# A change to a kernel

A Trainium2 kernel in raw Bass. Each change is traced through the code before it is run; then its result is given, and at the end why.

## The inputs

From the reference program:

~~~python
kernel_name = 'mk_metaformer_d1_conv_nchw256_r4_8d0fac'
~~~

The reference program's inputs, by name, type and shape:

~~~text
x: float32 [4, 64, 16, 16]
L0_conv_w_off: float32 [27, 64, 3, 3]
L0_conv_b_off: float32 [27]
L0_conv_w_dcn: float32 [64, 64, 3, 3]
L0_ffn_Wg: float32 [64, 8]
L0_ffn_bg: float32 [8]
L0_ffn_W1: float32 [8, 64, 256]
L0_ffn_b1: float32 [8, 256]
L0_ffn_W2: float32 [8, 256, 64]
L0_ffn_b2: float32 [8, 64]
~~~

## The kernel

This version passes the check below. Parts that the changes do not touch are left out, as marked.

~~~python
from contextlib import ExitStack
import concourse.bass as bass
from concourse import mybir
F32 = mybir.dt.float32
F32R = mybir.dt.float32r
I32 = mybir.dt.int32
U32 = mybir.dt.uint32
ACT = mybir.ActivationFunctionType
ALU = mybir.AluOpType
P = 128
NB, C, H, W = 4, 64, 16, 16
HW = H * W
NT = HW // P
KS = 3
TAPS = KS * KS
OM = 3 * TAPS
O = 64
E, HID = 8, 256
HC = HID // P
PAIRS = E // 2
ST = HW // P
RPT = P // W
HP, WP = H + 2, W + 2
GROUP = 3
# ... lines 25 to 58 stand in the diff
        def sb(name, shape, dt=F32):
            return ctx.enter_context(nc.sbuf_tensor(name, shape, dt))
        def ps(name):
            return ctx.enter_context(nc.psum_tensor(name, [P, 512], F32))
        def sem(name):
            return ctx.enter_context(nc.semaphore(name))
        xt = sb("xt", [P, NB * NT, C])
        xc = sb("xc", [C, NB, HW])
        woff_raw = sb("woff_raw", [P, TAPS, OM])
        wdcn_raw = sb("wdcn_raw", [P, TAPS, O])
        w1_raw = sb("w1_raw", [P, E, HID])
        wg_raw = sb("wg_raw", [P, E])
        boff_bc = sb("boff_bc", [P, OM])
        bg_bc = sb("bg_bc", [P, E])
# ... lines 73 to 76 left out
        wdcn_hi = sb("wdcn_hi", [P, TAPS, O], F32R)
        wdcn_lo = sb("wdcn_lo", [P, TAPS, O], F32R)
        w1_hi = sb("w1_hi", [P, E, HID], F32R)
        w1_lo = sb("w1_lo", [P, E, HID], F32R)
        wg_hl = sb("wg_hl", [P, 2 * E], F32R)
        ident = sb("ident", [P, P])
        fold = sb("fold", [P, O])
        sel_f = sb("sel_f", [2 * E, PAIRS, 2, O])
        sel = sb("sel", [2 * E, PAIRS, 2 * O], F32R)
        grid = sb("grid", [P, W])
        eight = sb("eight", [P, E])
# ... lines 88 to 94 left out
        base = sb("base", [P, NT, OM])
        st1 = sb("st1", [P, NB * NT, 6])
        mv1 = sb("mv1", [P, NB * NT, 2])
        ve1 = sb("ve1", [P, NB * NT])
        rs1 = sb("rs1", [P, NB * NT])
        xn1 = sb("xn1", [P, NB * NT, C])
# ... lines 101 to 107 left out
        mask = sb("mask", [P, 2, NT, TAPS])
# ... lines 109 to 116 left out
        c1 = sb("c1", [O, 2, HW])
        c2 = sb("c2", [O, 2, HW])
        t1 = sb("t1", [O, NB, HW])
        st2 = sb("st2", [P, NT, 6])
        mv2 = sb("mv2", [P, 2, NT, 2])
        ve2 = sb("ve2", [P, 2, NT])
        rs2 = sb("rs2", [P, 2, NT])
        xn2 = sb("xn2", [P, NT, C])
        xn2_hl = sb("xn2_hl", [P, NT, 2 * C], F32R)
        x2s = sb("x2s", [P, 2, HW], F32R)
        lg_sb = sb("lg_sb", [2 * E, HW])
        lg_a = sb("lg_a", [P, NT, E])
        logit = sb("logit", [P, NT, E])
        top = sb("top", [P, NT, 8])
        topi = sb("topi", [P, NT, 8], U32)
        topf = sb("topf", [P, NT, 2])
        diff = sb("diff", [P, NT])
        tanh_d = sb("tanh_d", [P, NT])
        pw = sb("pw", [P, NT, 2])
        onehot = sb("onehot", [P, NT, 2, E])
        gated = sb("gated", [P, NT, 2, E])
        wd = sb("wd", [P, NT, E])
        wd_hl = sb("wd_hl", [P, NT, 2 * E], F32R)
# ... lines 140 to 146 stand in the diff
        bank_o = ps("bank_o")
        bank_p = ps("bank_p")
        bank_c = ps("bank_c")
        bank_h = [ps("bank_h0"), ps("bank_h1")]
        bank_y = ps("bank_y")
        V0_BANKS = [bank_c, bank_y, bank_o, bank_h[1]]
        ld_xt0, ld_xt1, ld_xc, ld_woff, ld_wdcn = (sem(n) for n in ("ld_xt0", "ld_xt1", "ld_xc", "ld_woff", "ld_wdcn"))
        ld_w1, ld_w2, ld_wg, ld_boff, ld_bias = (sem(n) for n in ("ld_w1", "ld_w2", "ld_wg", "ld_boff", "ld_bias"))
        pool_const = sem("pool_const")
        base_ready, woff_ready, wdcn_ready, wg_ready, w1_ready, fold_ready, sel_ready = (
            sem(n) for n in ("base_ready", "woff_ready", "wdcn_ready", "wg_ready", "w1_ready", "fold_ready", "sel_ready"))
        dve_chain, act_chain, pool_chain = sem("dve_chain"), sem("act_chain"), sem("pool_chain")
        var1, rstd1, xn1_ready, xn1T, xpad_ready, xflat_ready = (
            sem(n) for n in ("var1", "rstd1", "xn1_ready", "xn1T", "xpad_ready", "xflat_ready"))
        om_done, om_saved, omT, pos_ready, tanh_done, dist_ready, hats_ready, haty_ready = (
            sem(n) for n in ("om_done", "om_saved", "omT", "pos_ready", "tanh_done", "dist_ready", "hats_ready", "haty_ready"))
        v_done, v_hi, v_lo = sem("v_done"), sem("v_hi"), sem("v_lo")
        at_dve, at_pool = sem("at_dve"), sem("at_pool")
# ... lines 165 to 172 stand in the diff
        CONSTS = 8
        block = ctx.enter_context(nc.Block())
        @block.sync
        def _(sp):
            sp.dma_start(xt[:, 0:NT, :], x_tok[:, 0:NT, :]).then_inc(ld_xt0, 16)
            sp.dma_start(xt[:, NT:, :], x_tok[:, NT:, :]).then_inc(ld_xt1, 16)
            sp.dma_start(boff_bc[:, :], b_off.partition_broadcast(P)).then_inc(ld_boff, 16)
            for half in range(2):
                sp.dma_start(wdcn_raw[half * C:(half + 1) * C, :, :], w_dcn).then_inc(ld_wdcn, 16)
            sp.dma_start(xc[:, :, :], x_ch).then_inc(ld_xc, 16)
# ... lines 183 to 195 left out
        def _(pool):
            pool.memset(ident[:, :], 0.0).then_inc(pool_const, 1)
            pool.wait_ge(pool_const, 1)
            pool.affine_select(out=ident[:, :], in_=ident[:, :], compare_op=ALU.not_equal, fill=1.0, base=0,
                               pattern=[[-1, P]], channel_multiplier=1).then_inc(pool_const, 1)
            pool.memset(power[:, :], -0.5).then_inc(pool_const, 1)
            pool.iota(pidx[:, :], pattern=[[0, 1]], base=0, channel_multiplier=1).then_inc(pool_const, 1)
            pool.iota(grid[:, :], pattern=[[1, W]], base=0, channel_multiplier=0,
                      allow_small_or_imprecise_dtypes=True).then_inc(pool_const, 1)
            pool.iota(tapyx[:, 0:TAPS], pattern=[[1, KS], [0, KS]], base=-1, channel_multiplier=0,
                      allow_small_or_imprecise_dtypes=True).then_inc(pool_const, 1)
            pool.iota(tapyx[:, TAPS:], pattern=[[0, KS], [1, KS]], base=-1, channel_multiplier=0,
                      allow_small_or_imprecise_dtypes=True).then_inc(pool_const, 1)
            pool.memset(xpad[:, :, :, :].bitcast(F32), 0.0).then_inc(pool_const, 1)
            def rstd(var, src, dst, n, ready):
                pool.wait_ge(var, n)
# ... lines 212 to 228 stand in the diff
                    pool.wait_ge(haty_ready, b + 1)
                if u >= AT_RING:
                    pool.wait_ge(tap_T, GROUP * (u - AT_RING + 1))
                ks = slice(g * GROUP, (g + 1) * GROUP)
                pool.tensor_tensor(
                    at[:, u % AT_RING, 1, :, :].rearrange("p k (y x) -> p k y x", x=W),
                    haty[:, b % 2, 1, ks, :].unsqueeze(3).broadcast_to([P, GROUP, H, W]),
# ... lines 236 to 257 stand in the diff
                        elif b > 0:
                            pool.wait_ge(fold_done, b)
                        prev = tmp[:, 0, :] if j == 1 else ya[:, j - 2, :]
                        pool.tensor_tensor(ya[:, j - 1, :], prev, tmp[:, j, :], ALU.add).then_inc(ya_ready, 1)
        @block.scalar
        def _(act):
            for half in range(2):
                act.dma_start(woff_raw[half * C:(half + 1) * C, :, :], w_off).then_inc(ld_woff, 16)
            act.wait_ge(pool_const, 3)
            act.activation(tanh_d[:, 0:1], power[:, 0:1], ACT.Tanh).then_inc(act_chain, 1)
            chain = [1]
            def chained(ins):
                chain[0] += 1
                ins.then_inc(act_chain, 1)
                act.wait_ge(act_chain, chain[0])
# ... lines 273 to 278 left out
            def save_offsets(b):
                act.wait_ge(om_done, b + 1)
                act.activation(om_sb[:, b % 2, :], bank_p[0:2 * OM, 0:HW], ACT.Copy).then_inc(om_saved, 1)
            def hat_steps(b):
                act.wait_ge(pos_ready, b + 1)
                act.activation(tanh_m[:, b % 2, :, :], pos[:, b % 2, :, 2 * TAPS:], ACT.Tanh, scale=0.5).then_inc(tanh_done, 1)
                act.wait_ge(dist_ready, b + 1)
                chained(act.activation(adist[:, :, :, :], dist[:, :, :, :], ACT.Abs))
                act.activation(hats[:, b % 2, :, :, :], adist[:, :, :, :], ACT.Relu, bias=1.0, scale=-1.0).then_inc(hats_ready, 1)
            def value_hi(b, piece):
                st, k0, n = V_PIECES[piece]
                bank = V0_BANKS[piece] if b == 0 else bank_p
                act.wait_ge(v_done, len(V_PIECES) * b + piece + 1)
                act.activation(v_hl[:, b, st, k0:k0 + n, 0:O], bank[:, 0:n * O].rearrange("p (k o) -> p k o", o=O),
                               ACT.Copy).then_inc(v_hi, 1)
            pad_image(0, bank_p, 0)
            save_offsets(0)
            hat_steps(0)
            for piece in range(len(V_PIECES)):
                value_hi(0, piece)
            pad_image(1, bank_h[0], 0)
            pad_image(2, bank_h[0], HW)
            pad_image(3, bank_h[1], 0)
            for slot in range(LAST_SLOT + 1):
                if slot < SLOTS:
                    act.wait_ge(tap_T, slot + 1)
                    if slot >= A_RING:
# ... lines 306 to 339 stand in the diff
                        act.activation(spread[:, b % 2, 2 * half:2 * half + 2, :].rearrange("p j t -> p (j t)"),
                                       bank_c[:, :], ACT.Copy).then_inc(spread_ready, 1)
                for b, i in ffn_steps(slot):
                    n = STEPS * b + i
                    act.wait_ge(h_done, n + 1)
                    if n == 0:
                        act.wait_ge(ld_bias, 48)
                    if n >= H_RING:
                        act.wait_ge(y_done, n - H_RING + 1)
                    act.activation(hid[:, n % H_RING, :], bank_h[n % 2][:, 0:HW], ACT.Gelu, bias=b1_col[:, i:i + 1]).then_inc(h_ready, 1)
        @block.vector
        def _(dve):
            chain = [0]
            def chained(ins):
                chain[0] += 1
                ins.then_inc(dve_chain, 1)
                dve.wait_ge(dve_chain, chain[0])
            def norm_stats(tiles, ready):
                for t in tiles:
                    last = dve.bn_stats(st1[:, t, :], xt[:, t, :])
                chained(last)
                for t in tiles:
                    last = dve.bn_aggr(mv1[:, t, :], st1[:, t, :])
                chained(last)
                a, z = tiles[0], tiles[-1] + 1
# ... lines 365 to 374 stand in the diff
            def make_base():
                dve.wait_ge(pool_const, 7)
                dve.tensor_scalar(prow_i[:, :], pidx[:, :], 4, None, ALU.arith_shift_right)
# ... lines 378 to 384 stand in the diff
                    dve.tensor_scalar(base[:, j, 0:TAPS], tapyx[:, 0:TAPS], float(j * RPT), None, ALU.add)
# ... lines 386 to 391 stand in the diff
                dve.wait_ge(omT, b + 1)
                chained(dve.tensor_tensor(pos_a[:, :, :], bank_p[:, 0:NT * 2 * OM].rearrange("p (j m) -> p j m", j=NT)[:, :, 0:OM],
                                          base[:, :, :], ALU.add))
                dve.tensor_tensor(pos[:, b % 2, :, :], bank_p[:, 0:NT * 2 * OM].rearrange("p (j m) -> p j m", j=NT)[:, :, OM:],
                                  pos_a[:, :, :], ALU.add).then_inc(pos_ready, 1)
                dve.wait_ge(pos_ready, b + 1)
                if b > 0:
                    dve.wait_ge(hats_ready, b)
                dve.tensor_tensor(dist[:, :, :, :],
                                  pos[:, b % 2, :, 0:2 * TAPS].unsqueeze(3).broadcast_to([P, NT, 2 * TAPS, W]),
                                  grid[:, :].unsqueeze(1).unsqueeze(1).broadcast_to([P, NT, 2 * TAPS, W]),
                                  ALU.subtract).then_inc(dist_ready, 1)
            def masked_hats(b):
                dve.wait_ge(tanh_done, b + 1)
                chained(dve.tensor_scalar(mask[:, b % 2, :, :], tanh_m[:, b % 2, :, :], 0.5, 0.5, ALU.mult, ALU.add))
                dve.wait_ge(hats_ready, b + 1)
                dve.tensor_tensor(haty[:, b % 2, :, :, :], hats[:, b % 2, :, 0:TAPS, :],
                                  mask[:, b % 2, :, :].unsqueeze(3).broadcast_to([P, NT, TAPS, H]), ALU.mult).then_inc(haty_ready, 1)
            def product(u):
                b, g = divmod(u, UNITS)
                if g == 0:
                    dve.wait_ge(haty_ready, b + 1)
                if u >= AT_RING:
                    dve.wait_ge(tap_T, GROUP * (u - AT_RING + 1))
                ks = slice(g * GROUP, (g + 1) * GROUP)
                dve.tensor_tensor(
                    at[:, u % AT_RING, 0, :, :].rearrange("p k (y x) -> p k y x", x=W),
                    haty[:, b % 2, 0, ks, :].unsqueeze(3).broadcast_to([P, GROUP, H, W]),
                    hats[:, b % 2, 0, TAPS + g * GROUP:TAPS + (g + 1) * GROUP, :].unsqueeze(2).broadcast_to([P, GROUP, H, W]),
                    ALU.mult).then_inc(at_dve, 1)
            def value_lo(b, piece):
                st, k0, n = V_PIECES[piece]
                bank = V0_BANKS[piece] if b == 0 else bank_p
                dve.wait_ge(v_hi, len(V_PIECES) * b + piece + 1)
                dve.tensor_tensor(v_hl[:, b, st, k0:k0 + n, O:], bank[:, 0:n * O].rearrange("p (k o) -> p k o", o=O),
                                  v_hl[:, b, st, k0:k0 + n, 0:O].bitcast(F32), ALU.subtract).then_inc(v_lo, 1)
            def split(hi, lo, raw, ready):
# ... lines 429 to 523 stand in the diff
                        dve.wait_ge(y_done, STEPS * b + i + 1)
                        dve.wait_ge(spread_ready, 2 * b + j // 2 + 1)
                        if b > 0:
                            dve.wait_ge(ya_ready, (PAIRS - 1) * (b - 1) + max(j, 1))
                        dve.scalar_tensor_tensor(tmp[:, j, :], bank_y[:, 0:HW], b2_col[:, j:j + 1], spread[:, b % 2, j, :],
                                                 ALU.add, ALU.mult).then_inc(tmp_ready, 1)
                    if i == STEPS - 1:
                        dve.wait_ge(fold_done, b + 1)
                        dve.tensor_tensor(fin[:, b, :], bank_c[0:O, 0:HW], t1[:, b, :], ALU.add).then_inc(fin_ready, 1)
        @block.tensor
        def _(pe):
            released = {}
            def take(name, sem_, value):
                if name in released:
                    pe.wait_ge(*released[name])
                released[name] = (sem_, value)
# ... lines 540 to 544 left out
            def conv(b):
                take("p", om_saved, b + 1)
                pe.wait_ge(xpad_ready, b + 1)
                for k in range(TAPS):
                    ky, kx = divmod(k, KS)
                    last = pe.matmul(bank_p[0:2 * OM, 0:HW], woff[:, k, :], xpad[:, b, ky:ky + H, kx:kx + W],
                                     start=(k == 0), stop=(k == TAPS - 1))
                last.then_inc(om_done, 1)
            def transpose_om(b):
                take("p", pos_ready, b + 1)
                for j in range(NT):
                    last = pe.transpose(bank_p[:, j * 2 * OM:(j + 1) * 2 * OM], om_sb[:, b % 2, j * P:(j + 1) * P],
                                        ident[0:2 * OM, 0:2 * OM])
                last.then_inc(omT, 1)
            def value(b, piece):
                st, k0, n = V_PIECES[piece]
                count = len(V_PIECES) * b + piece + 1
                if b == 0:
                    bank = V0_BANKS[piece]
                    released[("c", "y", "o", "h1")[piece]] = (v_lo, count)
                else:
                    bank = bank_p
                    take("p", v_lo, count)
                pe.wait_ge(wdcn_ready, 1)
                pe.wait_ge(xflat_ready, b + 1)
                src = xflat[:, b, st * P:(st + 1) * P]
# ... lines 571 to 576 stand in the diff
            conv(0)
            transpose_om(0)
            for piece in range(len(V_PIECES)):
                value(0, piece)
# ... lines 581 to 583 left out
            pe.wait_ge(v_lo, len(V_PIECES))
            transpose_xn(3, bank_h[1], 0)
            def sample(slot):
# ... lines 587 to 610 left out
            def expert_out(n):
                b, i = divmod(n, STEPS)
                e, c = divmod(i, HC)
                if n == 0:
                    pe.wait_ge(ld_w2, 16)
                if i % (2 * HC) == 0:
                    take("y", tmp_ready, PAIRS * b + i // (2 * HC) + 1)
                pe.wait_ge(h_ready, n + 1)
                half = O * (e % 2)
                pe.matmul(bank_y[half:half + O, 0:HW], w2_sb[:, e, c, :], hid[:, n % H_RING, :],
# ... lines 621 to 629 stand in the diff
                    if slot % GROUP == 0:
                        pe.wait_ge(at_dve, slot // GROUP + 1)
                        pe.wait_ge(at_pool, slot // GROUP + 1)
                    if slot >= 2:
                        pe.wait_ge(tap_lo, slot - 1)
                    for st in range(ST):
                        for j in range(NT):
# ... lines 637 to 683 stand in the diff
                        for j in range(2):
                            last = pe.matmul(bank_c[:, j * HW:(j + 1) * HW], sel[:, 2 * half + j, :], wt[:, :], start=True, stop=True)
                        last.then_inc(spread_done, 1)
# ... lines 687 to 693 stand in the diff
def kernel(**inputs):
    import numpy as np
    import concourse.bacc as bacc
    from concourse.bass_utils import run_bass_kernel_spmd
# ... lines 698 to 721 left out
~~~

## The check

Each version is built for the chip and then run in the instruction-level simulator with its race detector on. The run must end, and the outputs must be finite and agree with the reference within bounds. A version can fail by a data race, a semaphore race, a deadlock, NaN or inf, wrong values, a read of memory that it has not written, or a refusal by the build. The simulator fills memory that was never written with NaN and refuses most reads of bytes that still belong to an earlier tile.

## Change 1, to the kernel above

~~~diff
--- before.py
+++ after.py
@@ -25,34 +25,26 @@
 UNITS = TAPS // GROUP
 SLOTS = NB * TAPS
 STEPS = E * HC
-CHAIN = 4
-TAIL = 9
 V_PIECES = [(st, lo, n) for st in range(ST) for lo, n in ((0, 5), (5, 4))]
 LN_C_EPS, LN_T_EPS = 1e-6, 1e-5
-AT_RING, A_RING, H_RING, TMP_RING = 3, 3, 3, 4
-def tasks(slot):
-    b, k = divmod(slot, TAPS)
-    found = []
-    n, after = b + 1, b - 1
-    if n < NB:
-        found += {0: [("conv", n)], 1: [("offsets", n)], 2: [("mask", n)]}.get(k, [])
-        if 3 <= k < 3 + len(V_PIECES):
-            found.append(("value", n, k - 3))
-    if 0 <= after < NB:
-        found += {0: [("residual", after)], 1: [("stats", after)], 2: [("norm", after)],
-                  3: [("stack", after)], 4: [("gate", after)], 5: [("top", after)],
-                  6: [("weights", after)], 7: [("spread", after, 0)],
-                  8: [("spread", after, 1)]}.get(k, [])
-    return found
+AT_RING, A_RING, H_RING = 3, 4, 4
+LAG = 2
+WARM = 14
+CONV, OM_T, POSITIONS, HATS, HATY, VALUE = -9, -8, -7, -7, -5, -6
+RESIDUAL = TAPS - 1 + LAG
+T1_T, NORM, STACK, GATE, TOP, GATES, WEIGHTS, SPREAD, FFN = (RESIDUAL + i for i in (1, 2, 3, 4, 5, 6, 7, 8, 6))
+def due(slot, offset, first=0):
+    b, rest = divmod(slot - offset, TAPS)
+    return [b] if rest == 0 and first <= b < NB else []
+def pieces_due(slot, offset):
+    return [(b, piece) for piece in range(len(V_PIECES)) for b in due(slot, offset + piece, 1)]
 def ffn_steps(slot):
-    b, k = divmod(slot - TAPS - CHAIN, TAPS)
+    b, k = divmod(slot - FFN, TAPS)
     if b < 0 or b >= NB:
         return []
-    if b == NB - 1:
-        ends = [0, 2, 4, 5, 8, STEPS]
-        return [(b, i) for i in range(ends[k], ends[k + 1])] if k < len(ends) - 1 else []
-    return [(b, i) for i in range(STEPS * k // TAPS, STEPS * (k + 1) // TAPS)]
-LAST_SLOT = NB * TAPS + TAPS
+    ends = [STEPS * i // TAPS for i in range(TAPS + 1)] if b < NB - 1 else [0, 2, 4, 10, STEPS]
+    return [(b, i) for i in range(ends[k], ends[k + 1])] if k < len(ends) - 1 else []
+LAST_SLOT = TAPS * (NB - 1) + FFN + 3
 def metaformer_kernel(nc, x_tok, x_ch, w_off, b_off, w_dcn, wg, bg, w1, b1, w2, b2, out):
     ctx = ExitStack()
     with ctx:
@@ -140,7 +132,7 @@
         wt = sb("wt", [2 * E, HW], F32R)
         spread = sb("spread", [P, 2, PAIRS, HW])
         hid = sb("hid", [P, H_RING, HW])
-        tmp = sb("tmp", [P, TMP_RING, HW])
+        tmp = sb("tmp", [P, PAIRS, HW])
         ya = sb("ya", [P, 3, HW])
         fin = sb("fin", [O, NB, HW])
         bank_t = [ps("bank_t0"), ps("bank_t1")]
@@ -165,8 +157,8 @@
         tap_T, tap_hi, tap_lo, tap_mm = sem("tap_T"), sem("tap_hi"), sem("tap_lo"), sem("tap_mm")
         lo_half, t1_ready, t1T, var2, rstd2, xn2_ready, xn2T, x2s_ready = (
             sem(n) for n in ("lo_half", "t1_ready", "t1T", "var2", "rstd2", "xn2_ready", "xn2T", "x2s_ready"))
-        lg_done, lg_saved, lgT, diff_ready, tanh_d_done, wd_ready, wdT, wt_ready, spread_done, spread_ready = (
-            sem(n) for n in ("lg_done", "lg_saved", "lgT", "diff_ready", "tanh_d_done", "wd_ready", "wdT", "wt_ready",
+        lg_done, lg_saved, lgT, logit_ready, diff_ready, tanh_d_done, wd_ready, wdT, wt_ready, spread_done, spread_ready = (
+            sem(n) for n in ("lg_done", "lg_saved", "lgT", "logit_ready", "diff_ready", "tanh_d_done", "wd_ready", "wdT", "wt_ready",
                              "spread_done", "spread_ready"))
         h_done, h_ready, y_done, tmp_ready, ya_ready, fold_done, fin_ready, stored = (
             sem(n) for n in ("h_done", "h_ready", "y_done", "tmp_ready", "ya_ready", "fold_done", "fin_ready", "stored"))
@@ -212,17 +204,13 @@
                 pool.wait_ge(pool_const, 3)
                 pool.tensor_tensor(dst, src, power[:, 0:src.shape[1]], ALU.pow).then_inc(ready, 1)
             rstd(var1, ve1[:, 0:NT], rs1[:, 0:NT], 1, rstd1)
+            def split(hi, lo, raw, n, ready):
+                pool.tensor_copy(hi, raw).then_inc(pool_chain, 1)
+                pool.wait_ge(pool_chain, n)
+                pool.tensor_tensor(lo, raw, hi.bitcast(F32), ALU.subtract).then_inc(ready, 1)
+            pool.wait_ge(ld_wdcn, 32)
+            split(wdcn_hi[:, :, :], wdcn_lo[:, :, :], wdcn_raw[:, :, :], 1, wdcn_ready)
             rstd(var1, ve1[:, NT:], rs1[:, NT:], 2, rstd1)
-            pool.iota(eight[:, :], pattern=[[1, E]], base=0, channel_multiplier=0,
-                      allow_small_or_imprecise_dtypes=True).then_inc(sel_ready, 1)
-            pool.memset(sel_f[:, :, :, :], 0.0).then_inc(pool_chain, 1)
-            for i, row in enumerate((0, -E)):
-                pool.wait_ge(pool_chain, i + 1)
-                last = pool.affine_select(out=sel_f[:, :, :, :], in_=sel_f[:, :, :, :], compare_op=ALU.not_equal, fill=1.0,
-                                          base=row, pattern=[[-2, PAIRS], [-1, 2], [0, O]], channel_multiplier=1)
-                last.then_inc(pool_chain, 1)
-            pool.wait_ge(pool_chain, 3)
-            pool.tensor_copy(sel[:, :, :], sel_f[:, :, :, :].rearrange("r j e o -> r j (e o)")).then_inc(sel_ready, 1)
             def product(u):
                 b, g = divmod(u, UNITS)
                 if g == 0:
@@ -236,22 +224,28 @@
                     hats[:, b % 2, 1, TAPS + g * GROUP:TAPS + (g + 1) * GROUP, :].unsqueeze(2).broadcast_to([P, GROUP, H, W]),
                     ALU.mult).then_inc(at_pool, 1)
             product(0)
+            pool.iota(eight[:, :], pattern=[[1, E]], base=0, channel_multiplier=0,
+                      allow_small_or_imprecise_dtypes=True).then_inc(sel_ready, 1)
+            pool.memset(sel_f[:, :, :, :], 0.0).then_inc(pool_chain, 1)
+            for i, row in enumerate((0, -E)):
+                pool.wait_ge(pool_chain, i + 2)
+                pool.affine_select(out=sel_f[:, :, :, :], in_=sel_f[:, :, :, :], compare_op=ALU.not_equal, fill=1.0,
+                                   base=row, pattern=[[-2, PAIRS], [-1, 2], [0, O]], channel_multiplier=1).then_inc(pool_chain, 1)
+            product(1)
             pool.wait_ge(ld_w1, 32)
-            for e in range(E):
-                pool.tensor_copy(w1_hi[:, e, :], w1_raw[:, e, :]).then_inc(pool_chain, 1)
-                if e in (0, 4):
-                    product(1 + e // 4)
-                pool.wait_ge(pool_chain, 4 + e)
-                pool.tensor_tensor(w1_lo[:, e, :], w1_raw[:, e, :], w1_hi[:, e, :].bitcast(F32), ALU.subtract).then_inc(w1_ready, 1)
             for slot in range(LAST_SLOT + 1):
-                if slot % GROUP == 0 and UNITS <= slot // GROUP + 1 < NB * UNITS:
+                if slot % GROUP == 0 and 2 <= slot // GROUP + 1 < NB * UNITS:
                     product(slot // GROUP + 1)
-                for task, b, *_ in tasks(slot):
-                    if task == "stats":
-                        rstd(var2, ve2[:, b % 2, :], rs2[:, b % 2, :], b + 1, rstd2)
+                if 1 <= slot <= E:
+                    e = slot - 1
+                    split(w1_hi[:, e, :], w1_lo[:, e, :], w1_raw[:, e, :], 5 + e, w1_ready)
+                if slot == E + 1:
+                    pool.tensor_copy(sel[:, :, :], sel_f[:, :, :, :].rearrange("r j e o -> r j (e o)")).then_inc(sel_ready, 1)
+                for b in due(slot, T1_T):
+                    rstd(var2, ve2[:, b % 2, :], rs2[:, b % 2, :], b + 1, rstd2)
                 for b, i in ffn_steps(slot):
                     j = i // (2 * HC)
-                    if i % (2 * HC) == 2 * HC - 1 and j > 0:
+                    if i % (2 * HC) == 2 * HC - 1 and 0 < j < PAIRS - (b == NB - 1):
                         pool.wait_ge(tmp_ready, PAIRS * b + j + 1)
                         if j > 1:
                             pool.wait_ge(ya_ready, (PAIRS - 1) * b + j - 1)
@@ -306,34 +300,33 @@
                         act.wait_ge(tap_mm, slot - A_RING + 1)
                     act.activation(a_hi[:, slot % A_RING, :, :].rearrange("p s t -> p (s t)"), bank_t[slot % 2][:, :],
                                    ACT.Copy).then_inc(tap_hi, 1)
-                for task, b, *more in tasks(slot):
-                    if task == "conv":
-                        save_offsets(b)
-                    elif task == "offsets":
-                        hat_steps(b)
-                    elif task == "value":
-                        value_hi(b, *more)
-                    elif task == "residual":
-                        act.wait_ge(tap_mm, TAPS * (b + 1))
-                        if b >= 2:
-                            act.wait_ge(t1_ready, b - 1)
-                        act.activation(c1[:, b % 2, :], bank_o[O:2 * O, 0:HW], ACT.Copy).then_inc(lo_half, 1)
-                    elif task == "stack":
-                        act.wait_ge(xn2T, b + 1)
-                        if b >= 2:
-                            act.wait_ge(h_done, STEPS * (b - 1))
-                        act.activation(x2s[:, b % 2, :], bank_c[:, 0:HW], ACT.Copy).then_inc(x2s_ready, 1)
-                    elif task == "gate":
-                        act.wait_ge(lg_done, b + 1)
-                        act.activation(lg_sb[:, :], bank_c[0:2 * E, 0:HW], ACT.Copy).then_inc(lg_saved, 1)
-                    elif task == "top":
-                        act.wait_ge(diff_ready, b + 1)
-                        act.activation(tanh_d[:, :], diff[:, :], ACT.Tanh, scale=0.5).then_inc(tanh_d_done, 1)
-                    elif task == "weights":
-                        act.wait_ge(wdT, b + 1)
-                        act.activation(wt[:, :], bank_c[0:2 * E, 0:HW], ACT.Copy).then_inc(wt_ready, 1)
-                    elif task == "spread":
-                        half, = more
+                for b in due(slot, HATS, 1):
+                    hat_steps(b)
+                for b in due(slot, GATES):
+                    act.wait_ge(diff_ready, b + 1)
+                    act.activation(tanh_d[:, :], diff[:, :], ACT.Tanh, scale=0.5).then_inc(tanh_d_done, 1)
+                for b in due(slot, RESIDUAL):
+                    act.wait_ge(tap_mm, TAPS * (b + 1))
+                    if b >= 2:
+                        act.wait_ge(t1_ready, b - 1)
+                    act.activation(c1[:, b % 2, :], bank_o[O:2 * O, 0:HW], ACT.Copy).then_inc(lo_half, 1)
+                for b in due(slot, CONV, 1):
+                    save_offsets(b)
+                for b, piece in pieces_due(slot, VALUE):
+                    value_hi(b, piece)
+                for b in due(slot, STACK):
+                    act.wait_ge(xn2T, b + 1)
+                    if b >= 2:
+                        act.wait_ge(h_done, STEPS * (b - 1))
+                    act.activation(x2s[:, b % 2, :], bank_c[:, 0:HW], ACT.Copy).then_inc(x2s_ready, 1)
+                for b in due(slot, GATE):
+                    act.wait_ge(lg_done, b + 1)
+                    act.activation(lg_sb[:, :], bank_c[0:2 * E, 0:HW], ACT.Copy).then_inc(lg_saved, 1)
+                for b in due(slot, WEIGHTS):
+                    act.wait_ge(wdT, b + 1)
+                    act.activation(wt[:, :], bank_c[0:2 * E, 0:HW], ACT.Copy).then_inc(wt_ready, 1)
+                for half in range(2):
+                    for b in due(slot, SPREAD + half):
                         act.wait_ge(spread_done, 2 * b + half + 1)
                         if b >= 2:
                             act.wait_ge(tmp_ready, PAIRS * (b - 1))
@@ -365,10 +358,10 @@
                 dve.tensor_scalar(ve1[:, a:z], mv1[:, a:z, 1], LN_C_EPS, None, ALU.add).then_inc(ready, 1)
             def norm_apply(tiles, n):
                 dve.wait_ge(rstd1, n)
-                for t in tiles:
-                    last = dve.tensor_scalar(xn1[:, t, :], xt[:, t, :], mv1[:, t, 0:1], rs1[:, t:t + 1], ALU.subtract, ALU.mult)
-                chained(last)
                 a, z = tiles[0], tiles[-1] + 1
+                whole = [P, z - a, C]
+                chained(dve.tensor_tensor(xn1[:, a:z, :], xt[:, a:z, :], mv1[:, a:z, 0:1].broadcast_to(whole), ALU.subtract))
+                chained(dve.tensor_tensor(xn1[:, a:z, :], xn1[:, a:z, :], rs1[:, a:z].unsqueeze(2).broadcast_to(whole), ALU.mult))
                 chained(dve.tensor_copy(xn1_hl[:, a:z, 0:C], xn1[:, a:z, :]))
                 dve.tensor_tensor(xn1_hl[:, a:z, C:], xn1[:, a:z, :], xn1_hl[:, a:z, 0:C].bitcast(F32),
                                   ALU.subtract).then_inc(xn1_ready, 1)
@@ -378,7 +371,6 @@
                 chained(dve.tensor_scalar(pcol_i[:, :], pidx[:, :], W - 1, None, ALU.bitwise_and))
                 dve.tensor_copy(prow[:, :], prow_i[:, :])
                 chained(dve.tensor_copy(pcol[:, :], pcol_i[:, :]))
-                dve.wait_ge(ld_boff, 16)
                 chained(dve.tensor_scalar(tapyx[:, 0:TAPS], tapyx[:, 0:TAPS], prow[:, 0:1], None, ALU.add))
                 chained(dve.tensor_scalar(tapyx[:, TAPS:], tapyx[:, TAPS:], pcol[:, 0:1], None, ALU.add))
                 for j in range(NT):
@@ -386,6 +378,8 @@
                     dve.tensor_copy(base[:, j, TAPS:2 * TAPS], tapyx[:, TAPS:])
                     last = dve.memset(base[:, j, 2 * TAPS:], 0.0)
                 chained(last)
+            def add_bias():
+                dve.wait_ge(ld_boff, 16)
                 dve.tensor_tensor(base[:, :, :], base[:, :, :], boff_bc[:, :].unsqueeze(1).broadcast_to([P, NT, OM]),
                                   ALU.add).then_inc(base_ready, 1)
             def positions(b):
@@ -429,95 +423,93 @@
                 chained(dve.tensor_copy(hi, raw))
                 dve.tensor_tensor(lo, raw, hi.bitcast(F32), ALU.subtract).then_inc(ready, 1)
             first, rest = list(range(NT)), list(range(NT, NB * NT))
+            make_base()
             dve.wait_ge(ld_xt0, 16)
             norm_stats(first, var1)
+            add_bias()
+            norm_apply(first, 1)
             dve.wait_ge(ld_woff, 32)
             split(woff[:, :, 0:OM], woff[:, :, OM:], woff_raw[:, :, :], woff_ready)
-            norm_apply(first, 1)
-            make_base()
-            dve.wait_ge(ld_wdcn, 32)
-            split(wdcn_hi[:, :, :], wdcn_lo[:, :, :], wdcn_raw[:, :, :], wdcn_ready)
+            dve.wait_ge(ld_xt1, 16)
+            norm_stats(rest, var1)
+            dve.wait_ge(ld_wg, 32)
+            split(wg_hl[:, 0:E], wg_hl[:, E:], wg_raw[:, :], wg_ready)
+            dve.tensor_copy(fold[0:O, :], ident[0:O, 0:O])
+            dve.tensor_copy(fold[O:, :], ident[O:, O:]).then_inc(fold_ready, 1)
             dve.wait_ge(base_ready, 1)
             positions(0)
-            dve.wait_ge(ld_xt1, 16)
-            norm_stats(rest, var1)
+            norm_apply(rest, 2)
             masked_hats(0)
             product(0)
             for piece in range(len(V_PIECES)):
                 value_lo(0, piece)
-            norm_apply(rest, 2)
-            product(1)
-            product(2)
-            dve.wait_ge(ld_wg, 32)
-            split(wg_hl[:, 0:E], wg_hl[:, E:], wg_raw[:, :], wg_ready)
-            dve.tensor_copy(fold[0:O, :], ident[0:O, 0:O])
-            dve.tensor_copy(fold[O:, :], ident[O:, O:]).then_inc(fold_ready, 1)
             for slot in range(LAST_SLOT + 1):
+                for b in due(slot, POSITIONS, 1):
+                    positions(b)
+                for b in due(slot, HATY, 1):
+                    masked_hats(b)
+                for b, piece in pieces_due(slot, VALUE + 1):
+                    value_lo(b, piece)
+                if slot % GROUP == 0 and 1 <= slot // GROUP + 1 < NB * UNITS:
+                    product(slot // GROUP + 1)
                 if slot < SLOTS:
                     dve.wait_ge(tap_hi, slot + 1)
                     dve.tensor_tensor(a_lo[:, slot % A_RING, :, :].rearrange("p s t -> p (s t)"), bank_t[slot % 2][:, :],
                                       a_hi[:, slot % A_RING, :, :].bitcast(F32).rearrange("p s t -> p (s t)"),
                                       ALU.subtract).then_inc(tap_lo, 1)
-                if slot % GROUP == 0 and UNITS <= slot // GROUP + 1 < NB * UNITS:
-                    product(slot // GROUP + 1)
-                for task, b, *more in tasks(slot):
-                    if task == "offsets":
-                        positions(b)
-                    elif task == "mask":
-                        masked_hats(b)
-                    elif task == "value":
-                        value_lo(b, *more)
-                    elif task == "residual":
-                        if b == 0:
-                            dve.wait_ge(ld_xc, 16)
-                        dve.wait_ge(lo_half, b + 1)
-                        chained(dve.tensor_tensor(c2[:, b % 2, :], c1[:, b % 2, :], xc[:, b, :], ALU.add))
-                        dve.tensor_tensor(t1[:, b, :], bank_o[0:O, 0:HW], c2[:, b % 2, :], ALU.add).then_inc(t1_ready, 1)
-                    elif task == "stats":
-                        dve.wait_ge(t1T, b + 1)
-                        for j in range(NT):
-                            last = dve.bn_stats(st2[:, j, :], bank_c[:, j * O:(j + 1) * O])
-                        chained(last)
-                        for j in range(NT):
-                            last = dve.bn_aggr(mv2[:, b % 2, j, :], st2[:, j, :])
-                        chained(last)
-                        dve.tensor_scalar(ve2[:, b % 2, :], mv2[:, b % 2, :, 1], LN_T_EPS, None, ALU.add).then_inc(var2, 1)
-                    elif task == "norm":
-                        dve.wait_ge(rstd2, b + 1)
-                        for j in range(NT):
-                            last = dve.tensor_scalar(xn2[:, j, :], bank_c[:, j * O:(j + 1) * O], mv2[:, b % 2, j, 0:1],
-                                                     rs2[:, b % 2, j:j + 1], ALU.subtract, ALU.mult)
-                        chained(last)
-                        if b > 0:
-                            dve.wait_ge(xn2T, b)
-                        split(xn2_hl[:, :, 0:C], xn2_hl[:, :, C:], xn2[:, :, :], xn2_ready)
-                    elif task == "top":
-                        dve.wait_ge(lgT, b + 1)
-                        if b == 0:
-                            dve.wait_ge(ld_bias, 48)
-                        lg = bank_c[:, 0:NT * 2 * E].rearrange("p (j m) -> p j m", j=NT)
-                        chained(dve.tensor_tensor(lg_a[:, :, :], lg[:, :, 0:E],
-                                                  bg_bc[:, :].unsqueeze(1).broadcast_to([P, NT, E]), ALU.add))
-                        chained(dve.tensor_tensor(logit[:, :, :], lg[:, :, E:], lg_a[:, :, :], ALU.add))
-                        for j in range(NT):
-                            last = dve.max(top[:, j, :], logit[:, j, :])
-                        chained(last)
-                        dve.tensor_tensor(diff[:, :], top[:, :, 0], top[:, :, 1], ALU.subtract).then_inc(diff_ready, 1)
-                        for j in range(NT):
-                            last = dve.max_index(topi[:, j, :], top[:, j, :], logit[:, j, :])
-                        chained(last)
-                        chained(dve.tensor_copy(topf[:, :, :], topi[:, :, 0:2]))
-                        if b == 0:
-                            dve.wait_ge(sel_ready, 1)
-                        dve.tensor_tensor(onehot[:, :, :, :], eight[:, :].unsqueeze(1).unsqueeze(1).broadcast_to([P, NT, 2, E]),
-                                          topf[:, :, :].unsqueeze(3).broadcast_to([P, NT, 2, E]), ALU.is_equal)
-                        dve.wait_ge(tanh_d_done, b + 1)
-                        dve.tensor_scalar(pw[:, :, 0], tanh_d[:, :], 0.5, 0.5, ALU.mult, ALU.add)
-                        chained(dve.tensor_scalar(pw[:, :, 1], tanh_d[:, :], -0.5, 0.5, ALU.mult, ALU.add))
-                        chained(dve.tensor_tensor(gated[:, :, :, :], onehot[:, :, :, :],
-                                                  pw[:, :, :].unsqueeze(3).broadcast_to([P, NT, 2, E]), ALU.mult))
-                        chained(dve.tensor_tensor(wd[:, :, :], gated[:, :, 0, :], gated[:, :, 1, :], ALU.add))
-                        split(wd_hl[:, :, 0:E], wd_hl[:, :, E:], wd[:, :, :], wd_ready)
+                for b in due(slot, RESIDUAL):
+                    if b == 0:
+                        dve.wait_ge(ld_xc, 16)
+                    dve.wait_ge(lo_half, b + 1)
+                    chained(dve.tensor_tensor(c2[:, b % 2, :], c1[:, b % 2, :], xc[:, b, :], ALU.add))
+                    dve.tensor_tensor(t1[:, b, :], bank_o[0:O, 0:HW], c2[:, b % 2, :], ALU.add).then_inc(t1_ready, 1)
+                for b in due(slot, T1_T):
+                    dve.wait_ge(t1T, b + 1)
+                    for j in range(NT):
+                        last = dve.bn_stats(st2[:, j, :], bank_c[:, j * O:(j + 1) * O])
+                    chained(last)
+                    for j in range(NT):
+                        last = dve.bn_aggr(mv2[:, b % 2, j, :], st2[:, j, :])
+                    chained(last)
+                    dve.tensor_scalar(ve2[:, b % 2, :], mv2[:, b % 2, :, 1], LN_T_EPS, None, ALU.add).then_inc(var2, 1)
+                for b in due(slot, NORM):
+                    dve.wait_ge(rstd2, b + 1)
+                    for j in range(NT):
+                        last = dve.tensor_scalar(xn2[:, j, :], bank_c[:, j * O:(j + 1) * O], mv2[:, b % 2, j, 0:1],
+                                                 rs2[:, b % 2, j:j + 1], ALU.subtract, ALU.mult)
+                    chained(last)
+                    if b > 0:
+                        dve.wait_ge(xn2T, b)
+                    split(xn2_hl[:, :, 0:C], xn2_hl[:, :, C:], xn2[:, :, :], xn2_ready)
+                for b in due(slot, TOP):
+                    dve.wait_ge(lgT, b + 1)
+                    if b == 0:
+                        dve.wait_ge(ld_bias, 48)
+                    lg = bank_c[:, 0:NT * 2 * E].rearrange("p (j m) -> p j m", j=NT)
+                    chained(dve.tensor_tensor(lg_a[:, :, :], lg[:, :, 0:E],
+                                              bg_bc[:, :].unsqueeze(1).broadcast_to([P, NT, E]), ALU.add))
+                    dve.tensor_tensor(logit[:, :, :], lg[:, :, E:], lg_a[:, :, :], ALU.add).then_inc(logit_ready, 1)
+                    dve.wait_ge(logit_ready, b + 1)
+                    for j in range(NT):
+                        last = dve.max(top[:, j, :], logit[:, j, :])
+                    chained(last)
+                    dve.tensor_tensor(diff[:, :], top[:, :, 0], top[:, :, 1], ALU.subtract).then_inc(diff_ready, 1)
+                    for j in range(NT):
+                        last = dve.max_index(topi[:, j, :], top[:, j, :], logit[:, j, :])
+                    chained(last)
+                    chained(dve.tensor_copy(topf[:, :, :], topi[:, :, 0:2]))
+                    if b == 0:
+                        dve.wait_ge(sel_ready, 1)
+                    dve.tensor_tensor(onehot[:, :, :, :], eight[:, :].unsqueeze(1).unsqueeze(1).broadcast_to([P, NT, 2, E]),
+                                      topf[:, :, :].unsqueeze(3).broadcast_to([P, NT, 2, E]), ALU.is_equal)
+                for b in due(slot, GATES):
+                    dve.wait_ge(tanh_d_done, b + 1)
+                    dve.tensor_scalar(pw[:, :, 0], tanh_d[:, :], 0.5, 0.5, ALU.mult, ALU.add)
+                    chained(dve.tensor_scalar(pw[:, :, 1], tanh_d[:, :], -0.5, 0.5, ALU.mult, ALU.add))
+                    chained(dve.tensor_tensor(gated[:, :, :, :], onehot[:, :, :, :],
+                                              pw[:, :, :].unsqueeze(3).broadcast_to([P, NT, 2, E]), ALU.mult))
+                    chained(dve.tensor_tensor(wd[:, :, :], gated[:, :, 0, :], gated[:, :, 1, :], ALU.add))
+                    split(wd_hl[:, :, 0:E], wd_hl[:, :, E:], wd[:, :, :], wd_ready)
                 for b, i in ffn_steps(slot):
                     if i % (2 * HC) == 2 * HC - 1:
                         j = i // (2 * HC)
@@ -571,6 +563,8 @@
                 pe.matmul(bank[:, 0:n * O], src, wdcn_hi[:, k0:k0 + n, :], start=True, stop=False)
                 pe.matmul(bank[:, 0:n * O], src, wdcn_lo[:, k0:k0 + n, :], start=False, stop=True).then_inc(v_done, 1)
             pe.wait_ge(pool_const, 2)
+            for _ in range(WARM):
+                pe.matmul(bank_y[:, 0:P], ident[:, :], ident[:, :], start=True, stop=True)
             released["p"] = (xflat_ready, 1)
             transpose_xn(0, bank_p, 0)
             pe.wait_ge(woff_ready, 1)
@@ -621,9 +615,14 @@
                           start=(c == 0), stop=(c == HC - 1)).then_inc(y_done, 1)
                 if i == STEPS - 1:
                     take("c", fin_ready, b + 1)
-                    pe.wait_ge(ya_ready, (PAIRS - 1) * (b + 1))
                     pe.wait_ge(fold_ready, 1)
-                    pe.matmul(bank_c[0:O, 0:HW], fold[:, :], ya[:, PAIRS - 2, :], start=True, stop=True).then_inc(fold_done, 1)
+                    last_b = b == NB - 1
+                    pe.wait_ge(ya_ready, (PAIRS - 1) * (b + 1) - last_b)
+                    last = pe.matmul(bank_c[0:O, 0:HW], fold[:, :], ya[:, PAIRS - 2 - last_b, :], start=True, stop=not last_b)
+                    if last_b:
+                        pe.wait_ge(tmp_ready, PAIRS * NB)
+                        last = pe.matmul(bank_c[0:O, 0:HW], fold[:, :], tmp[:, PAIRS - 1, :], start=False, stop=True)
+                    last.then_inc(fold_done, 1)
             pending = []
             for slot in range(LAST_SLOT + 1):
                 if slot < SLOTS:
@@ -637,47 +636,46 @@
                             last = pe.transpose(bank_t[slot % 2][:, st * HW + j * P:st * HW + (j + 1) * P],
                                                 at[:, slot // GROUP % AT_RING, j, slot % GROUP, st * P:(st + 1) * P], ident[:, :])
                     last.then_inc(tap_T, 1)
-                if 1 <= slot <= SLOTS:
-                    sample(slot - 1)
-                for task, b, *more in tasks(slot):
-                    if task == "conv":
-                        conv(b)
-                    elif task == "offsets":
-                        pe.wait_ge(om_saved, b + 1)
-                        transpose_om(b)
-                    elif task == "value":
-                        value(b, *more)
-                    elif task == "stats":
-                        take("c", xn2_ready, b + 1)
-                        pe.wait_ge(t1_ready, b + 1)
-                        for j in range(NT):
-                            last = pe.transpose(bank_c[:, j * O:(j + 1) * O], t1[:, b, j * P:(j + 1) * P], ident[0:O, 0:O])
-                        last.then_inc(t1T, 1)
-                    elif task == "stack":
-                        take("c", x2s_ready, b + 1)
-                        pe.wait_ge(xn2_ready, b + 1)
-                        for j in range(NT):
-                            last = pe.transpose(bank_c[:, j * P:(j + 1) * P], xn2_hl[:, j, :].bitcast(F32), ident[:, :])
-                        last.then_inc(xn2T, 1)
-                    elif task == "gate":
-                        take("c", lg_saved, b + 1)
-                        pe.wait_ge(wg_ready, 1)
-                        pe.wait_ge(x2s_ready, b + 1)
-                        pe.matmul(bank_c[0:2 * E, 0:HW], wg_hl[:, :], x2s[:, b % 2, :], start=True, stop=True).then_inc(lg_done, 1)
-                    elif task == "top":
-                        pe.wait_ge(lg_saved, b + 1)
-                        take("c", wd_ready, b + 1)
-                        for j in range(NT):
-                            last = pe.transpose(bank_c[:, j * 2 * E:(j + 1) * 2 * E], lg_sb[:, j * P:(j + 1) * P], ident[0:2 * E, 0:2 * E])
-                        last.then_inc(lgT, 1)
-                    elif task == "weights":
-                        take("c", wt_ready, b + 1)
-                        pe.wait_ge(wd_ready, b + 1)
-                        for j in range(NT):
-                            last = pe.transpose(bank_c[0:2 * E, j * P:(j + 1) * P], wd_hl[:, j, :].bitcast(F32), ident[:, :])
-                        last.then_inc(wdT, 1)
-                    elif task == "spread":
-                        half, = more
+                if LAG <= slot < SLOTS + LAG:
+                    sample(slot - LAG)
+                for b in due(slot, CONV, 1):
+                    conv(b)
+                for b in due(slot, OM_T, 1):
+                    pe.wait_ge(om_saved, b + 1)
+                    transpose_om(b)
+                for b, piece in pieces_due(slot, VALUE):
+                    value(b, piece)
+                for b in due(slot, T1_T):
+                    take("c", xn2_ready, b + 1)
+                    pe.wait_ge(t1_ready, b + 1)
+                    for j in range(NT):
+                        last = pe.transpose(bank_c[:, j * O:(j + 1) * O], t1[:, b, j * P:(j + 1) * P], ident[0:O, 0:O])
+                    last.then_inc(t1T, 1)
+                for b in due(slot, STACK):
+                    take("c", x2s_ready, b + 1)
+                    pe.wait_ge(xn2_ready, b + 1)
+                    for j in range(NT):
+                        last = pe.transpose(bank_c[:, j * P:(j + 1) * P], xn2_hl[:, j, :].bitcast(F32), ident[:, :])
+                    last.then_inc(xn2T, 1)
+                for b in due(slot, GATE):
+                    take("c", lg_saved, b + 1)
+                    pe.wait_ge(wg_ready, 1)
+                    pe.wait_ge(x2s_ready, b + 1)
+                    pe.matmul(bank_c[0:2 * E, 0:HW], wg_hl[:, :], x2s[:, b % 2, :], start=True, stop=True).then_inc(lg_done, 1)
+                for b in due(slot, TOP):
+                    pe.wait_ge(lg_saved, b + 1)
+                    take("c", logit_ready, b + 1)
+                    for j in range(NT):
+                        last = pe.transpose(bank_c[:, j * 2 * E:(j + 1) * 2 * E], lg_sb[:, j * P:(j + 1) * P], ident[0:2 * E, 0:2 * E])
+                    last.then_inc(lgT, 1)
+                for b in due(slot, WEIGHTS):
+                    take("c", wt_ready, b + 1)
+                    pe.wait_ge(wd_ready, b + 1)
+                    for j in range(NT):
+                        last = pe.transpose(bank_c[0:2 * E, j * P:(j + 1) * P], wd_hl[:, j, :].bitcast(F32), ident[:, :])
+                    last.then_inc(wdT, 1)
+                for half in range(2):
+                    for b in due(slot, SPREAD + half):
                         take("c", spread_ready, 2 * b + half + 1)
                         pe.wait_ge(wt_ready, b + 1)
                         pe.wait_ge(sel_ready, 2)
@@ -687,7 +685,7 @@
                 for b, i in ffn_steps(slot):
                     hidden(b, i)
                     pending.append(STEPS * b + i)
-                    if len(pending) > 1:
+                    if len(pending) > LAG:
                         expert_out(pending.pop(0))
             while pending:
                 expert_out(pending.pop(0))
~~~

### Trace

1. Hunks in order.
- Constants: TAPS=9, LAG=2, so RESIDUAL=10, T1_T=11, NORM=12, STACK=13, GATE=14, TOP=15, GATES=16, WEIGHTS=17, SPREAD=18, FFN=16, and LAST_SLOT=27+16+3=46. A_RING and H_RING become 4; `tasks` becomes `due`.
- `tmp` gets PAIRS=4 rows, the same as TMP_RING=4. The semaphore `logit_ready` is new.
- Pool: `split` of wdcn moves here, sel constants are built later, w1 is split in slots 1 to 8, and the last image drops one `ya` addition.
- ACT: tasks are reordered under `due`.
- DVE: `norm_apply` uses broadcast operands, `add_bias` is separate, the setup order changes, value_lo comes one slot later, and GATES is separated from TOP.
- PE: WARM matmuls on bank_y, sample lagged by LAG, expert_out lagged by LAG, TOP released by logit_ready, and a two-matmul fold for the last image.

2. Does every task fall inside the slot range? SPREAD+1 for b=3 is 27+19=46, the last slot. FFN for b=3 starts at 43 with four entries, 43 to 46. Conv(1) is at slot 0. All are reached.

3. Pool chain counts. `split(..., 1, wdcn_ready)` makes pool_chain 1, memset makes 2, the affine_selects wait for 2 and 3 and make 3 and 4. The w1 split with `5 + e` waits for 5 after its first copy, and for 12 at e=7. The counts agree. `sel` is copied at slot 9, after waits of at least 5 that need both affine_selects complete; this closes. product(1) stands before the loop, and slot 3 issues product(2), so units run in order.

4. DVE setup. `make_base` waits `pool_const, 7`, which covers ident, power, pidx, grid and tapyx. `add_bias` follows `chained(last)` and waits `ld_boff, 16`. `fold` reads ident after that same pool_const wait. `norm_apply` chains the subtract before the in-place multiply, so its read of xn1 is ordered. rstd1 at 2 comes from the Pool after var1 reaches 2, and DVE raises var1 to 2 without needing rstd1 at 2. This part holds.

5. WARM writes `bank_y[:, 0:P]` from ident after `pool_const, 2`. Bank_y is next written by value(0,1) on the same engine, and the Trainium skill's tensor engine page has matmuls complete in program order. Nobody reads before v_done. Closed.

6. Fold for b=3: ya waits for 3*4-1=11, reads `ya[:, 1, :]`, and the second matmul waits `tmp_ready, 16` before adding tmp row 3. Pool skips j=3 there. The sums agree.

7. Now the lag of two on PE against DVE's unchanged FFN waits. `if len(pending) > LAG` pops n-2 after hidden(n). For b<3, ends = [0,1,3,5,7,8,10,12,14,16]. Hence slot 16 has step 0, slot 17 has 1,2, slot 18 has 3,4, slot 19 has 5,6, slot 20 has 7, slot 21 has 8,9, slot 22 has 10,11, slot 23 has 12,13, slot 24 has 14,15.
DVE in the same slots runs, where i%4==3, `dve.wait_ge(y_done, STEPS * b + i + 1)`. So DVE blocks at the end of a slot until PE has reached hidden(i+2). Question: does PE need a later DVE slot to get there?

8. First trips. i=3: DVE slot 18 waits for y_done 4, given by expert_out(3) after hidden(5) in PE slot 19. PE slot 19 needs tap_lo 18 for its taps and 18 for sample(17); DVE has passed slot 17. OM_T(3) needs om_saved from ACT. Spread waits spread_ready 1 from ACT. PE arrives.
i=7: DVE slot 20 waits for y_done 8, after hidden(9) in PE slot 21. Value(3,0) there waits the released pos_ready 4; positions(3) is due at 27-7=20 and runs on DVE before the FFN loop of slot 20. at_dve 8 comes from product(7), issued in DVE slot 18. PE arrives.

9. Middle trip, i=11: DVE slot 22 waits for y_done 12. PE slot 22 pops 8 and 9 (hidden 10, 11). Expert_out(11) needs hidden(13), in slot 23. In PE slot 23 the order is taps, sample, conv, OM_T, value pieces, and FFN last. Value is due at 27-6+piece: pieces 0,1,2,3 at slots 21,22,23,24. So slot 23 issues value(3,2), whose `take("p", v_lo, count)` first waits on what piece 1 left: count = 4*3+1+1 = 14 on v_lo.
Who raises v_lo to 14? value_lo(3,1), under `pieces_due(slot, VALUE + 1)`: 27-5+1 = slot 23 on DVE. DVE in slot 22 raised it only to 13 with piece 0, and now sits in the FFN loop of slot 22.

10. The cycle: DVE slot 22 waits for y_done 12; y_done 12 needs PE slot 23 past value(3,2); value(3,2) waits for v_lo 14; v_lo 14 stands behind DVE's wait in program order. Can any other instruction raise either count? y_done is raised only by expert_out, once per step, and stands at 10. v_lo is raised only by value_lo on DVE. The order within slots is fixed by the Python loops, and each engine runs its own stream; a wait blocks what follows. No schedule escapes it.

11. Does an earlier image meet this? Images 1 and 2 have their values at slots 3 to 6 and 12 to 15, before the first FFN slot 16. So slots 22/23 are the first trip. The omitted `hidden` and `sample` bodies cannot supply v_lo or y_done as the printed lines allot them.

12. A second instance even without value: DVE slot 24 (b=0, i=15) waits for y_done 16. Expert_out(15) follows hidden(17), in PE slot 26, behind WEIGHTS(1), which waits `wd_ready, 2`; that comes from DVE GATES(1) at slot 25, after the block. A cycle again.

13. Is something else met earlier, such as a race in rings? A_RING=4: ACT at slot 4 waits tap_mm 1, and sample(0) runs in PE slot 2. hats[0] is rewritten by hat_steps(2) at slot 11, after tap_T waits that cover products 0 to 2. Nothing is found here.

14. Weighing: the deadlock at DVE slot 22 against PE slot 23 is certain on every schedule and rests on printed lines alone. The forecast is that the run stops with DVE waiting on y_done, PE waiting on v_lo, and the rest starved behind them.

Verdict before the run: it deadlocks (chance of passing: 3 in 100).

### Result

The version deadlocked.

~~~text
DeadlockException: Deadlock detected!
simulate(): machine quiescent with 7 timeline(s) still parked — deadlock:
  Core 0: DVE waits for PE, PE waits for DVE.
  Core 0: DVE is stuck at I-931 (EventSemaphore, just before kernel.py:520): y_done (Sem165) is 10 and must be >= 12. PE I-1667 (Matmult, kernel.py:614) would add 1, but comes 7 instructions after I-1656, where PE is stuck; 53 more instructions would add to it.
  Core 0: PE is stuck at I-1656 (EventSemaphore, just before kernel.py:563): v_lo (Sem137) is 13 and must be >= 14. DVE I-934 (TensorTensor, kernel.py:420) would add 1, but comes 2 instructions after I-931, where DVE is stuck; 2 more instructions would add to it.
  Core 0: PL is stuck at I-161 (EventSemaphore, just before kernel.py:255): tmp_ready (Sem166) is 2 and must be >= 3. DVE I-932 (TensorScalarPtr, kernel.py:520) would add 1, but comes 1 instruction after I-931, where DVE is stuck; 13 more instructions would add to it.
  Core 0: ACT is stuck at I-405 (Activation, kernel.py:286): v_done (Sem135) is 14 and must be >= 15. PE I-1658 (Matmult, kernel.py:564) would add 1, but comes 2 instructions after I-1656, where PE is stuck; 1 more instruction would add to it.
  Core 0: SP is stuck at I-67 (DMACopy, kernel.py:185): fin_ready (Sem169) is 0 and must be >= 1. DVE I-963 (TensorTensor, kernel.py:524) would add 1, but comes 19 instructions after I-931, where DVE is stuck; 3 more instructions would add to it.
~~~

## Trying a fix

Steps 9 and 10 found it: DVE stands in slot 22 with `y_done` at 10 of 12, PE in slot 23 with `v_lo` at 13 of 14. Step 12 is the same slip. DVE and Pool must consume FFN steps in the slot where PE pops them.

~~~diff
--- before.py
+++ after.py
@@ -46,4 +46,9 @@
     return [(b, i) for i in range(ends[k], ends[k + 1])] if k < len(ends) - 1 else []
 LAST_SLOT = TAPS * (NB - 1) + FFN + 3
+def popped(slot):
+    count = sum(len(ffn_steps(s)) for s in range(slot + 1))
+    return count if slot == LAST_SLOT else max(0, count - LAG)
+def out_steps(slot):
+    return [divmod(n, STEPS) for n in range(popped(slot - 1), popped(slot))]
 def metaformer_kernel(nc, x_tok, x_ch, w_off, b_off, w_dcn, wg, bg, w1, b1, w2, b2, out):
     ctx = ExitStack()
@@ -244,5 +249,5 @@
                 for b in due(slot, T1_T):
                     rstd(var2, ve2[:, b % 2, :], rs2[:, b % 2, :], b + 1, rstd2)
-                for b, i in ffn_steps(slot):
+                for b, i in out_steps(slot):
                     j = i // (2 * HC)
                     if i % (2 * HC) == 2 * HC - 1 and 0 < j < PAIRS - (b == NB - 1):
@@ -511,5 +516,5 @@
                     chained(dve.tensor_tensor(wd[:, :, :], gated[:, :, 0, :], gated[:, :, 1, :], ALU.add))
                     split(wd_hl[:, :, 0:E], wd_hl[:, :, E:], wd[:, :, :], wd_ready)
-                for b, i in ffn_steps(slot):
+                for b, i in out_steps(slot):
                     if i % (2 * HC) == 2 * HC - 1:
                         j = i // (2 * HC)
~~~

Step 11 moves to DVE slot 23, after `value_lo(3, 1)`; step 15 moves to slot 26, after GATES(1). Each `y_done` wait then needs only PE's same slot. All 64 steps remain, with the last ones flushed in slot 46. Folds fall in slots 26, 35 and 43, and each next holder of `bank_c` finds its release. The remaining risk is a race or a left-out body that the deadlock hid. Chance of passing: 88 in 100.

The patched version passed the check.

The run confirms that shifting the DVE and Pool loops by LAG steps ends the deadlock in the simulator; the patched version was not run on a chip. It cures the fault without adding a wait and keeps every part of the change. It gives up the earlier slot places of the DVE products and Pool additions. Neither hunk was run alone, so the run does not show that Pool, too, had to move, as the try says. The forecast leaves out the fourth fold, in slot 46.

## Why change 1 failed

The rule comes from the code and the message: a wait blocks everything later on its own engine, and here each count is raised only behind the other engine's wait.

The earlier kernel held one step back, and placed PE and DVE value pieces in the same slot. The deeper lag alone does not make the reported cycle. With the new slot places and one step held, step 11 would be popped after hidden(12), still in PE slot 23 behind value(3,2). That cycle also needs `value_lo(3, 1)` in DVE slot 23, one slot after PE's `value(3, 1)`. The second cycle, in step 12, does need the lag of two: with one step held, step 15 would be popped in PE slot 25, before WEIGHTS(1).

A chip would hang too: the Trainium skill's hang page lists unsatisfiable semaphore waits as a cause.

The trace in hindsight. The trace's forecast was right, and steps 9 and 10 decided it. ACT's wait for v_done 15 is piece 2 of image 3, which stands behind the same PE wait. Step 8 assumes what `sample` waits for, and step 11 dismisses the left-out bodies of `hidden` and `sample`; the result settles both, since the run did get past slots 18 and 20 and stopped at the pair named. The second cycle in step 12 recounts correctly (step 17 in PE slot 26, `wd_ready` 2 from DVE slot 25) but was not run. The patched version lacks it: 16+1+2-2 = 17 puts step 15 in DVE slot 26, after GATES of image 1.

To carry over. When a change moves an increment or a wait to another place in a slot-scheduled kernel, list what the producer must pass before the increment and check that none of those waits depends on work that stands behind the consumer's own wait. Moving the consumer's wait by the producer's lag is one way to restore this.
